# A change to a kernel

A Trainium2 kernel in raw Bass. Each change is traced through the code before it is run; then its result is given, and at the end why.

## The inputs

From the reference program:

~~~python
kernel_name = 'mk_flamingo_gated_d2_seqx_r8_0a5cc0'
~~~

The reference program's inputs, by name, type and shape:

~~~text
x: float32 [16, 64, 512]
ctx_4096: float32 [16, 64, 512]
mask_BxSxS2_ff0: float32 [16, 64, 64]
g_xattn: float32 [2]
g_ffn: float32 [2]
L0_xattn_wq: float32 [512, 4096]
L0_xattn_wk: float32 [512, 1024]
L0_xattn_wv: float32 [512, 1024]
L0_xattn_wo: float32 [4096, 512]
L0_ffn_Wg: float32 [1376, 512]
L0_ffn_Wu: float32 [1376, 512]
L0_ffn_Wd: float32 [512, 1376]
L1_xattn_Wq: float32 [64, 64]
L1_xattn_bq: float32 [64]
L1_xattn_Wk: float32 [64, 64]
L1_xattn_bk: float32 [64]
L1_xattn_Wv: float32 [64, 64]
L1_xattn_bv: float32 [64]
L1_ffn_W_base: float32 [512, 512]
L1_ffn_b_base: float32 [512]
L1_ffn_lora_A: float32 [16, 8, 512]
L1_ffn_lora_B: float32 [16, 512, 8]
L1_ffn_router_W: float32 [16, 512]
L1_ffn_router_b: float32 [16]
L1_ffn_domain_prior: float32 [16]
L1_ffn_active: int32 [4]
~~~

## The kernel

This version passes the check below. Parts that the changes do not touch are left out, as marked.

~~~python
from contextlib import ExitStack
import numpy as np
import concourse.bass as bass
from concourse import mybir
ALU = mybir.AluOpType
ACT = mybir.ActivationFunctionType
F32 = mybir.dt.float32
F32R = mybir.dt.float32r
BF16 = mybir.dt.bfloat16
I32 = mybir.dt.int32
AX_X = mybir.AxisListType.X
P = 128
B, S, D = 16, 64, 512
NT = B * S // P
DC = D // P
HQ, HKV, DH = 32, 8, 128
NPAIR = HQ // 2
UNITS = 2
UT = NT // UNITS
HALF = 512
EPS = 1e-5
# ... lines 22 to 24 left out
FGROUPS = [(0, 512), (512, 512), (1024, F - 1024)]
# ... lines 26 to 31 left out
def f32(ap):
    return ap.bitcast(F32)
# ... lines 34 to 44 left out
    def sb(self, name, shape, dt=F32, stack=None):
        return (stack or self.stack).enter_context(self.nc.sbuf_tensor(name, shape, dt))
    def ps(self, name, shape, dt=F32, stack=None):
        return (stack or self.stack).enter_context(self.nc.psum_tensor(name, shape, dt))
    def sem(self, name):
        return self.stack.enter_context(self.nc.semaphore(name))
def mm3(pe, out, a_hi, a_lo, b_hi, b_lo, first, last):
    pe.matmul(out, a_hi, b_hi, start=first, stop=False)
    pe.matmul(out, a_hi, b_lo, start=False, stop=False)
    return pe.matmul(out, a_lo, b_hi, start=False, stop=last)
def attention_block(cx, K, x_dram, ctx_dram, mask_dram, wq_dram, wk_dram, wv_dram, wo_dram, trig_dram,
                    ffn_dram):
    nc = cx.nc
    with ExitStack() as st:
        def sb(name, shape, dt=F32):
            return cx.sb(name, shape, dt, st)
# ... lines 61 to 63 left out
        wkv_raw = [area.take(f"wkv_raw{i}", [P, DC, DH]) for i in range(2)]
# ... lines 65 to 69 left out
        trig = sb("trig", [P, 2, S])
        wq_raw = sb("wq_raw", [P, 2, DC, 2 * DH])
        wq_hi = [sb(f"wq_hi{i}", [P, DC, 2 * DH], F32R) for i in range(2)]
        wq_lo = [sb(f"wq_lo{i}", [P, DC, 2 * DH], F32R) for i in range(2)]
        wo_raw = sb("wo_raw", [P, 2, 2, D])
        wo_hi = [sb(f"wo_hi{i}", [P, 2, D], F32R) for i in range(2)]
        wo_lo = [sb(f"wo_lo{i}", [P, 2, D], F32R) for i in range(2)]
# ... lines 77 to 79 left out
        vT = sb("vT", [P, HALF])
        v_nat = sb("v_nat", [P, NT, DH])
        rope_cos = sb("rope_cos", [P, 2, HALF])
        rope_swap = sb("rope_swap", [P, 2, HALF])
        prob = [sb(f"prob{i}", [P, UT, 2, S]) for i in range(2)]
        row_max = sb("row_max", [P, 2, 2 * UT])
        row_inv = sb("row_inv", [P, 2, 2 * UT])
# ... lines 87 to 94 stand in the diff
        stats = sb("stats", [P, NT, 6])
        meanvar = sb("meanvar", [P, NT, 2])
        rstd = sb("rstd", [P, NT])
        var_eps = sb("var_eps", [P, NT])
        bank = [cx.ps(f"bank{i}", [P, HALF], F32, st) for i in range(8)]
        proj, score, trans, av, wo_ps = bank[0:2], bank[2], bank[3], bank[4:6], bank[6:8]
        transB = [trans[:, q * 2 * P:(q + 1) * 2 * P].bitcast(BF16).rearrange("p (c n) -> p c n", c=DC) for q in range(2)]
        sem = cx.sem
        s_ctx_in = [sem(f"s_ctx_in{i}") for i in range(4)]
        s_x_in = [sem(f"s_x_in{i}") for i in range(4)]
        s_const_in = sem("s_const_in")
        s_wq_in = [sem(f"s_wq_in{i}") for i in range(2)]
        s_wo_in = [sem(f"s_wo_in{i}") for i in range(2)]
        s_wkv_in = [sem(f"s_wkv_in{i}") for i in range(2)]
        s_trig_in = sem("s_trig_in")
# ... lines 110 to 120 stand in the diff
        s_proj_read = sem("s_proj_read")
        s_vT = sem("s_vT")
        s_v = sem("s_v")
# ... lines 124 to 141 left out
        PIECES = [("w", w, r, 0, D, P if r < FT - 1 else FL) for w in range(2) for r in range(FT)]
# ... lines 143 to 150 left out
        def column(p):
            kind, w, r = PIECES[p][:3]
# ... lines 153 to 158 left out
        FIRST = [("k", 0), ("v", 0), ("k", 1), ("v", 1), ("q", 0, 0), ("q", 1, 0), ("q", 0, 1), ("q", 1, 1),
                 ("Q", 0, 0), ("Q", 1, 0), ("Q", 0, 1), ("Q", 1, 1)]
        LATER = [("k", 0), ("q", 0, 0), ("q", 1, 0), ("k", 1), ("q", 0, 1), ("q", 1, 1), ("v", 0),
                 ("Q", 0, 0), ("Q", 1, 0), ("v", 1), ("Q", 0, 1), ("Q", 1, 1)]
# ... lines 163 to 169 stand in the diff
            return ITEMS[G].index(tuple(item))
        SLOT_ITEMS = {(0, 0): [(0, p) for p in (7, 8, 9)], (0, 1): [(0, 10), (0, 11), (1, 0)],
                      (1, 0): [(1, p) for p in (1, 2, 3)], (1, 1): [(1, p) for p in (4, 5, 6)]}
        def slots(g, last):
            for jp in range(2):
                for u in range(UNITS):
                    ii = [(g + d, p) for d, p in SLOT_ITEMS[jp, u] if g + d < HKV and (g + d > 0 or p >= NLEAD)]
                    yield jp, u, 4 * g + 2 * jp + u, ii
        def v_of_slot(g, jp, u):
            if g > 0 and (jp, u) == (0, 0):
                return g, 0
            if g > 0 and (jp, u) == (0, 1):
                return g, 1
            return None
        def next_unit(jp, u):
            return (jp, u + 1) if u < UNITS - 1 else (1 - jp, 0)
        def run_groups(body):
            for g in range(HKV):
                body(g, g == HKV - 1)
        def run_slots(slot):
            for g in range(HKV):
                for s in slots(g, g == HKV - 1):
                    slot(g, g == HKV - 1, *s)
        NQP = 2
        block = st.enter_context(nc.Block())
        @block.sync
        def _(sp):
# ... lines 197 to 202 left out
            def load_wq(j, par):
                sp.dma_start(wq_raw[:, par], wq_v[:, :, bass.ds(j * 2 * DH, 2 * DH)]).then_inc(s_wq_in[par], 16)
            def load_wo(j, par):
                sp.dma_start(wo_raw[:, par], wo_v[:, bass.ds(j * 2, 2), :]).then_inc(s_wo_in[par], 16)
            def load_wkv(g, which):
                src = (wk_v, wv_v)[which][:, :, bass.ds(g * DH, DH)]
                sp.dma_start(wkv_raw[which][:, :, :], src).then_inc(s_wkv_in[which], 16)
            def load_ctx(i):
                sp.dma_start(ctx_nat[i // 2][:, 2 * (i % 2):2 * (i % 2) + 2, :], ctx_v[:, 2 * i:2 * i + 2, :]
                             ).then_inc(s_ctx_in[i], 16)
            def load_x(i):
# ... lines 214 to 223 stand in the diff
            load_wq(1, 1)
            load_wo(0, 0)
# ... lines 226 to 234 stand in the diff
                    else:
                        sp.wait_ge(s_p_quant, n_quant(p - 3) + 1)
                src = ffn_dram[w][r * P:r * P + rows, lo:lo + n]
                sp.dma_start(w_raw[p % 3][0:rows, 0:n], src).then_inc(s_p_in[p % 3], 16)
            def store_piece(p):
                kind, w, r, lo, n, rows = PIECES[p]
                if kind == "max":
# ... lines 242 to 244 left out
                if kind == "w":
# ... lines 246 to 248 left out
                k, kl, c0, cols = n // P, n % P, lo // P, slice(r * P, (r + 1) * P)
                sp.dma_start(K.T_dram[2][:, c0:c0 + k, cols], w_out[q % 2][:, 0:k, :]).then_inc(s_p_out[q % 2], 16)
                if kl:
                    sp.dma_start(K.T_dram[2][0:kl, c0 + k, cols], w_out[q % 2][0:kl, k, :]
                                 ).then_inc(s_p_out[q % 2], 16)
            def next_weights(m, u):
                g, jp = m // 2, m % 2
                if jp == 1 and u == 0 and g + 2 < HKV:
                    sp.wait_ge(s_wkv_lo, 2 * g + 4)
# ... lines 258 to 275 stand in the diff
                if (p := piece_at(V + 1)) is not None and p > 0:
                    load_piece(p)
                if (p := piece_at(V - 3)) is not None:
# ... lines 279 to 292 left out
            sp.wait_ge(s_proj, NI * (HKV - 1) + pos_of(HKV - 1, "v", 1) + 1)
# ... lines 294 to 298 left out
            sp.wait_ge(s_proj, NI * HKV)
            sp.wait_ge(s_p_row, 5 * 16)
            for dst, src in zip(K.W.row + [K.W.row_d], K.scale_dram):
                sp.dma_start(dst[:, :], src.partition_broadcast(P)).then_inc(K.s_w_in, 16)
            load_base(sp, K.raw1, K.a)
        @block.tensor
        def _(pe):
            pe.wait_ge(K.s_ident, 2)
            def transpose_tile(n):
                t = n % NT
                if n < NT:
                    pe.wait_ge(s_ctx_in[t // 2], 16)
# ... lines 311 to 330 stand in the diff
                    hf, w = ITEMS[G][pos][1], int(kind == "v")
                    wh, wl, ah, al = wkv_hi[w], wkv_lo[w], ctxT_hi, ctxT_lo
                    cols = slice(0, DH)
                else:
                    h, hf = ITEMS[G][pos][1:]
# ... lines 336 to 346 stand in the diff
                pe.wait_ge(s_rope, 2 * NR * G + 2 * max(ridx(G, pos_of(G, *i)) for i in need) + 2)
                if U > 0:
                    pe.wait_ge(s_soft, 5 * (U - 1) + 1)
                for n in range(2 * UT):
                    b = 2 * UT * u + n
                    mm = pe.matmul(score[:, n * S:(n + 1) * S], q_rope[jp][:, b], k_rope[:, b * S:(b + 1) * S],
                                   start=True, stop=True)
                mm.then_inc(s_score, 1)
            def v_transpose(G, hf, out):
                pos = pos_of(G, "v", hf)
                pe.wait_ge(s_proj_read, NI * G + pos + 1)
                for tl in range(UT):
                    mm = pe.transpose(out[:, tl * P:(tl + 1) * P], vT[:, tl * P:(tl + 1) * P], K.ident[:, :])
                mm.then_inc(s_vT, 1)
# ... lines 361 to 367 stand in the diff
                        pe.wait_ge(s_oT_hi, 2 * U + 2)
                    pe.wait_ge(s_acc, UT * U + tl + 1)
                    for h in range(2):
                        pe.matmul(out, oT_hi[:, tl, h], wo_hi[jp][:, h, :], start=(h == 0), stop=False)
                        pe.matmul(out, oT_hi[:, tl, h], wo_lo[jp][:, h, :], start=False, stop=False)
                    if tl == 0:
                        pe.wait_ge(s_oT_lo, 2 * U + 2)
                    for h in range(2):
                        mm = pe.matmul(out, oT_lo[:, tl, h], wo_hi[jp][:, h, :], start=False, stop=(h == 1))
                    mm.then_inc(s_wo, 1)
            def weight_transposes(p):
                if p is None or PIECES[p][0] == "max":
# ... lines 380 to 386 left out
                    mm = pe.transpose(transB[q % 2][0:wd, c, 0:rows], w_quant[q % 2][0:rows, c * P:c * P + wd],
                                      K.ident_b[0:rows, 0:rows])
                mm.then_inc(s_p_T, 1)
# ... lines 390 to 399 stand in the diff
            for n in range(UT + 2, NT):
                transpose_tile(n)
# ... lines 402 to 423 stand in the diff
                    output(U - 1)
                if (v := v_of_slot(g, jp, u)) is not None:
                    v_transpose(*v, proj[pos_of(v[0], "v", v[1]) % 2])
# ... lines 427 to 429 left out
                for tl in range(UT):
                    mm = pe.transpose(trans[:, tl * P:(tl + 1) * P], prob[u][:, tl], K.ident[:, :])
                mm.then_inc(s_probT, 1)
                if U < 2 * NPAIR - 1:
                    score_unit(g if (jp, u) != (1, UNITS - 1) else g + 1, *next_unit(jp, u))
# ... lines 435 to 453 left out
        def _(act):
            def wq_piece(par, nth, c):
                if c == 0:
                    act.wait_ge(s_wq_in[par], 16 * (nth + 1))
                act.copy(wq_hi[par][:, 2 * c:2 * c + 2, :], wq_raw[:, par, 2 * c:2 * c + 2, :]).then_inc(s_wq_hi, 1)
            def wo_piece(par, nth, c):
                if c == 0:
                    act.wait_ge(s_wo_in[par], 16 * (nth + 1))
                act.copy(wo_hi[par][:, c, :], wo_raw[:, par, c, :]).then_inc(s_wo_hi, 1)
            def wkv_piece(G, which):
                act.wait_ge(s_wkv_in[which], 16 * (G + 1))
                act.copy(wkv_hi[which][:, :, :], wkv_raw[which][:, :, :]).then_inc(s_wkv_hi, 1)
            def hi_tile(n):
                t = n % NT
                dst = ctxT_hi if n < NT else xnT_hi
                act.wait_ge(s_tr, n + 1)
                act.copy(dst[:, :, t * P:(t + 1) * P], bank[4 + n % 4][:, :].rearrange("p (c t) -> p c t", c=DC)
                         ).then_inc(s_tr_hi, 1)
            def evacuate(G, pos):
                bankp, stream = proj[pos % 2], NI * G + pos
                if ITEMS[G][pos][0] == "v":
                    act.wait_ge(s_proj, stream + 1)
                    act.copy(vT[:, :], bankp[:, :]).then_inc(s_proj_read, 1)
                else:
                    r = NR * G + ridx(G, pos)
                    act.wait_ge(s_cos, r + 1)
                    if r >= 2:
                        act.wait_ge(s_rope, 2 * r - 2)
                    rp = r % 2
                    act.copy(rope_swap[0:64, rp, :], bankp[64:128, :])
                    act.copy(rope_swap[64:128, rp, :], bankp[0:64, :]).then_inc(s_proj_read, 1)
            def v_copy(G, hf, src):
                act.wait_ge(s_vT, 2 * G + hf + 1)
                act.copy(v_nat[:, UT * hf:UT * hf + UT, :], src[:, :].rearrange("p (t d) -> p t d", t=UT)).then_inc(s_v, 1)
            def exp_unit(U):
                act.wait_ge(s_soft, 5 * U + 3)
                act.activation(prob[U % 2][:, :, :, :], prob[U % 2][:, :, :, :], ACT.Exp).then_inc(s_exp, 1)
# ... lines 491 to 535 stand in the diff
                    return
                act.wait_ge(s_p_scale, column(p) + 1)
                if kind == "d":
                    act.wait_ge(s_p_in[p % 3], 16 * (p // 3 + 1))
                raw = w_raw[p % 3][0:rows, 0:n]
                act.activation(raw, raw, ACT.Copy, bias=MAGIC, scale=w_inv[0:rows, column(p):column(p) + 1]
                               ).then_inc(s_p_shift, 1)
            def evict(p):
                kind, w, r, lo, n, rows = PIECES[p]
                if kind == "max":
# ... lines 546 to 555 left out
            def body(g, last):
                for jp, u, U, items in slots(g, last):
# ... lines 558 to 566 left out
                    act.copy(probT[:, :, :], trans[:, :].rearrange("p (t n) -> p t n", t=UT)).then_inc(s_probT_sb, 1)
# ... lines 568 to 581 left out
                    if (p := piece_at(2 * U - 1)) is not None:
                        evict(p)
                    for G, pos in items[1:]:
                        evacuate(G, pos)
            run_groups(body)
        @block.vector
        def _(dve):
            def lo_tile(n):
                t = n % NT
                hi, lo = (ctxT_hi, ctxT_lo) if n < NT else (xnT_hi, xnT_lo)
                dve.wait_ge(s_tr_hi, n + 1)
# ... lines 593 to 618 stand in the diff
                rp = r % 2
                dve.wait_ge(s_proj, NI * G + pos + 1)
                if r >= 2:
                    dve.wait_ge(s_rope, 2 * r - 2)
                dve.tensor_tensor(out=rope_cos[:, rp, :].rearrange("p (b s) -> p b s", s=S),
                                  in0=proj[pos % 2][:, :].rearrange("p (b s) -> p b s", s=S),
                                  in1=cos_b, op=ALU.mult).then_inc(s_cos, 1)
            def soft_first(U):
# ... lines 627 to 636 left out
                dve.tensor_tensor(out=pr, in0=pr, in1=row_max[:, u, :].unsqueeze(2).to_broadcast([P, n, S]),
                                  op=ALU.subtract).then_inc(s_soft, 1)
            def soft_sum(U):
# ... lines 640 to 642 left out
                dve.tensor_reduce(out=row_max[:, u, :], in_=pr, op=ALU.add, axis=AX_X).then_inc(s_soft, 1)
                dve.wait_ge(s_soft, 5 * U + 4)
                dve.reciprocal(row_inv[:, u, :], row_max[:, u, :]).then_inc(s_soft, 1)
            def accumulate(T, t):
# ... lines 647 to 671 stand in the diff
                kind, w, r, lo, n, rows = PIECES[p]
                if kind == "d":
                    return
                v, j = n_small(p), lo // HALF
                dve.wait_ge(s_p_in[p % 3], 16 * (p // 3 + 1))
                dve.tensor_reduce(out=w_amax[0:rows, j:j + 1], in_=w_raw[p % 3][0:rows, 0:n], op=ALU.max, axis=AX_X,
                                  apply_absolute_value=True).then_inc(s_p_amax, 1)
                v += 1
                if kind == "max":
                    if lo + n < F:
# ... lines 682 to 693 left out
            def to_int(p):
                kind, w, r, lo, n, rows = PIECES[p]
# ... lines 696 to 703 left out
            def slot(g, last, jp, u, U, items):
# ... lines 705 to 715 left out
                for par in range(2):
                    dve.tensor_tensor(out=oT_lo[:, :, :, par, :],
                                      in0=av[par][:, :].rearrange("p (t h q) -> p t h q", t=UT, h=2),
                                      in1=f32(oT_hi[:, :, :, par, :]), op=ALU.subtract).then_inc(s_oT_lo, 1)
# ... lines 720 to 734 left out
            for t in range(UT):
                dve.wait_ge(s_acc, UT * (2 * NPAIR - 2) + t + 3)
                dve.bn_stats(K.stats[:, t, :], K.x[:, t, :]).then_inc(s_x_stat, 1)
            for t in range(UT):
                dve.wait_ge(s_x_stat, t + 1)
                dve.bn_aggr(K.meanvar[:, t, :], K.stats[:, t, :]).then_inc(s_x_stat, 1)
            dve.wait_ge(s_x_stat, 2 * UT)
            dve.tensor_scalar(K.var_eps[:, 0:UT], K.meanvar[:, 0:UT, 1], EPS, None, ALU.add).then_inc(s_x_stat, 1)
# ... lines 743 to 745 left out
        def _(pool):
            def lo_piece(hi, lo, raw, s_hi, s_lo, value):
                pool.wait_ge(s_hi, value)
# ... lines 749 to 758 stand in the diff
                         2 * G + which + 1)
            def rotate(G, pos):
                it, r = ITEMS[G][pos], NR * G + ridx(G, pos)
                rp = r % 2
                sw = rope_swap[:, rp, :].rearrange("p (b s) -> p b s", s=S)
                pool.wait_ge(s_proj_read, NI * G + pos + 1)
                pool.tensor_tensor(out=sw, in0=sw, in1=sin_b, op=ALU.mult).then_inc(s_rope, 1)
                pool.wait_ge(s_rope, 2 * r + 1)
                if it[0] == "k":
                    dst = k_rope[:, it[1] * HALF:(it[1] + 1) * HALF].rearrange("p (b s) -> p b s", s=S)
                else:
                    dst = q_rope[int(it[0] == "Q")][:, it[2] * HALF // S:(it[2] + 1) * HALF // S, it[1], :]
                pool.tensor_tensor(out=dst, in0=rope_cos[:, rp, :].rearrange("p (b s) -> p b s", s=S), in1=sw,
                                   op=ALU.add
                                   ).then_inc(s_rope, 1)
            def normalise(U):
                u, n = U % 2, 2 * UT
                pr = prob[u][:, :, :, :].rearrange("p t b k -> p (t b) k")
                pool.wait_ge(s_soft, 5 * U + 5)
                pool.tensor_tensor(out=pr, in0=pr, in1=row_inv[:, u, :].unsqueeze(2).to_broadcast([P, n, S]),
# ... lines 779 to 785 stand in the diff
            pool.memset(K.ident[:, :], 0.0).then_inc(K.s_ident, 1)
            pool.wait_ge(K.s_ident, 1)
# ... lines 788 to 791 left out
            pool.memset(K.minus_half[:, :], -0.5).then_inc(K.s_ident, 1)
            pool.memset(K.log_eps[:, :], LOG_EPS).then_inc(K.s_ident, 1)
# ... lines 794 to 815 stand in the diff
                        wq_piece(jp, 2 * g + jp + 2, u)
                    if not last and jp == 0:
                        wkv_piece(g + 1, u)
                    if U < 2 * NPAIR - 1:
                        normalise(U + 1)
                    for k, (G, pos) in enumerate(items):
                        if ITEMS[G][pos][0] != "v":
                            rotate(G, pos)
                        if k == 0 and not (last and jp == 1):
                            wo_piece(1 - jp, 2 * g + jp + 1, u)
# ... lines 826 to 841 left out
    R, sb = Raw1(), area.take
# ... lines 843 to 851 left out
def load_block1(sp, W, R, a):
    def load(dst, src):
        sp.dma_start(dst, src).then_inc(R.s_in, 16)
# ... lines 855 to 870 left out
def tail_block(cx, K, W, W1, R, ctx_dram, out_dram):
    nc = cx.nc
    with ExitStack() as st:
        def sb(name, shape, dt=F32):
            return cx.sb(name, shape, dt, st)
# ... lines 876 to 896 left out
        base_hi, base_lo = (sb(f"l1_base_{n}", [P, DC, D], F32R) for n in ("hi", "lo"))
        low_hi, low_lo = (sb(f"l1_low_{n}", [P, DC, NLOW], F32R) for n in ("hi", "lo"))
# ... lines 899 to 910 left out
        stats, meanvar = sb("b_stats", [P, NT, 6]), sb("b_meanvar", [P, NT, 2])
        var_eps, rstd = sb("b_var_eps", [P, NT]), sb("b_rstd", [P, NT])
        xn = sb("b_xn", [P, D])
# ... lines 914 to 934 left out
        sem = cx.sem
# ... lines 936 to 958 left out
        s_stat, s_rstd, s_xn = sem("s_b_stat"), sem("s_b_rstd"), sem("s_b_xn")
# ... lines 960 to 970 left out
        def after(eng, s, value):
            if value > 0:
                eng.wait_ge(s, value)
        def bank_free(pe, *uses):
            for t, s, value in uses:
                if ok(t):
                    pe.wait_ge(s, value)
# ... lines 978 to 980 left out
        def _(pe):
# ... lines 982 to 986 left out
            def gate_mm(t, n):
                lo, w = FGROUPS[n]
# ... lines 989 to 995 left out
            def up_mm(t, n):
                lo, w = FGROUPS[n]
# ... lines 998 to 1023 left out
            def v_item(t):
                pe.wait_ge(s_xn, t + 1)
# ... lines 1026 to 1050 left out
            def attend(t, tb):
# ... lines 1052 to 1057 left out
                cols = slice(tb * P, (tb + 1) * P)
# ... lines 1059 to 1213 left out
        def _(dve):
            def front(t):
# ... lines 1216 to 1219 left out
                dve.tensor_scalar(f_xn[:, :], K.x[:, t, :], K.meanvar[:, t, 0:1], K.rstd[:, t:t + 1],
                                  ALU.subtract, ALU.mult).then_inc(s_f_xn, 1)
# ... lines 1222 to 1229 left out
                dve.tensor_scalar(x_half[i][:, :], x_scale[i][:, :], 0.5, None, ALU.mult).then_inc(s_front, 1)
            def scale_gate(t, n):
# ... lines 1232 to 1238 left out
                dve.scalar_tensor_tensor(out=gate[m % 2][:, 0:w], in0=gate_ps[:, 0:w], scalar=x_scale[t % 2][:, :],
                                         in1=W.row[0][:, lo:lo + w], op0=ALU.mult, op1=ALU.mult).then_inc(s_gate, 1)
            def scale_up(t, n):
# ... lines 1242 to 1244 left out
                dve.scalar_tensor_tensor(out=up[m % 2][:, 0:w], in0=up_ps[:, 0:w], scalar=x_half[t % 2][:, :],
                                         in1=W.row[1][:, lo:lo + w], op0=ALU.mult, op1=ALU.mult).then_inc(s_up, 1)
            def make_h(t, n):
# ... lines 1248 to 1252 left out
                dve.scalar_tensor_tensor(out=h[:, lo:lo + w], in0=tanh[m % 2][:, 0:w], scalar=1.0, in1=up[m % 2][:, 0:w],
                                         op0=ALU.add, op1=ALU.mult).then_inc(s_h, 1)
            def h_scales(t):
# ... lines 1256 to 1264 left out
                dve.tensor_tensor(out=h_gate[i][:, :], in0=h_scale[i][:, :], in1=K.gate[:, 2:3], op=ALU.mult).then_inc(s_hs, 1)
            def output(t):
                dve.wait_ge(s_down, t + 1)
                after(dve, s_add, t)
                dve.scalar_tensor_tensor(out=f_y[:, :], in0=gate_ps[:, :], scalar=h_gate[t % 2][:, :], in1=W.row_d[:, :],
                                         op0=ALU.mult, op1=ALU.mult).then_inc(s_out, 1)
            def statistics(t):
                dve.wait_ge(s_add, t + 1)
                dve.bn_stats(stats[:, t, :], K.x[:, t, :]).then_inc(s_stat, 1)
                dve.wait_ge(s_stat, 3 * t + 1)
                dve.bn_aggr(meanvar[:, t, :], stats[:, t, :]).then_inc(s_stat, 1)
                dve.wait_ge(s_stat, 3 * t + 2)
                dve.tensor_scalar(var_eps[:, t:t + 1], meanvar[:, t, 1:2], EPS, None, ALU.add).then_inc(s_stat, 1)
            def normalise(t):
                dve.wait_ge(s_rstd, t + 1)
                after(dve, s_v_ps, t)
                dve.tensor_scalar(xn[:, :], K.x[:, t, :], meanvar[:, t, 0:1], rstd[:, t:t + 1], ALU.subtract, ALU.mult
                                  ).then_inc(s_xn, 1)
            def lo_qk(t, par):
                dve.wait_ge(s_qk_hi[par], t + 1)
                dve.scalar_tensor_tensor(out=qk_lo[par][:, :], in0=misc_ps[:, :], scalar=W1.bias[:, :], in1=f32(qk_hi[par][:, :]),
                                         op0=ALU.add, op1=ALU.subtract).then_inc(s_qk_lo[par], 1)
            def add_v(t):
                dve.wait_ge(s_v_ps, t + 1)
                after(dve, s_av, 4 * t)
                dve.tensor_tensor(out=v[:, :, :], in0=misc_ps[:, :].rearrange("p (c n) -> p c n", c=DC),
                                  in1=W1.bv_row[:, :].unsqueeze(1).to_broadcast([P, DC, P]), op=ALU.add).then_inc(s_v, 1)
# ... lines 1292 to 1298 left out
            def residual(t):
# ... lines 1300 to 1303 left out
                dve.scalar_tensor_tensor(out=x3[i][:, :], in0=av_ps[:, :], scalar=K.gate[:, 1:2], in1=K.x[:, t, :],
                                         op0=ALU.mult, op1=ALU.add).then_inc(s_x3, 1)
                dve.wait_ge(s_x3, w + 1)
                dve.bn_stats(x3_stats[:, :], x3[i][:, :]).then_inc(s_x3, 1)
# ... lines 1308 to 1311 left out
                dve.tensor_scalar(x3_ve[:, :], x3_mv[:, 1:2], EPS, None, ALU.add).then_inc(s_x3, 1)
# ... lines 1313 to 1317 left out
            def x3_lo(t):
                dve.wait_ge(s_x3T_hi, t + 1)
                dve.tensor_tensor(out=x3T_lo[:, :, :], in0=y_ps[:, :].rearrange("p (c n) -> p c n", c=DC),
                                  in1=f32(x3T_hi[:, :, :]), op=ALU.subtract).then_inc(s_x3T_lo, 1)
            def route(t):
# ... lines 1323 to 1325 left out
                dve.tensor_tensor(out=logit[:, :], in0=y_ps[:, NZ:NLOW], in1=logit_row[:, :], op=ALU.add).then_inc(s_z, 1)
                dve.wait_ge(s_z, w + 1)
                dve.tensor_reduce(out=neg_lmax[:, :], in_=logit[:, :], op=ALU.max, axis=AX_X, negate=True).then_inc(s_z, 1)
            def route_end(t):
# ... lines 1330 to 1333 left out
                dve.tensor_scalar(alpha[:, :], logit[:, :], linv[:, :], None, ALU.mult).then_inc(s_z, 1)
                dve.wait_ge(s_z, w + 4)
                after(dve, s_zT, t)
                dve.tensor_tensor(out=z[:, :, :, :],
# ... lines 1338 to 1340 left out
                                  op=ALU.mult).then_inc(s_z, 1)
# ... lines 1342 to 1347 left out
            def finish(t):
# ... lines 1349 to 1352 left out
                dve.scalar_tensor_tensor(out=result[i][:, :], in0=y_ps[:, :], scalar=K.gate[:, 3:4], in1=x3[i][:, :],
                                         op0=ALU.mult, op1=ALU.add).then_inc(s_res, 1)
            def selection():
# ... lines 1356 to 1361 left out
                dve.tensor_scalar(act_neg[:, :], act_f[:, :], 0.0, float(E_ALL), ALU.is_lt, ALU.mult).then_inc(s_sel, 1)
                dve.wait_ge(s_sel, 4)
                dve.tensor_tensor(out=act_neg[:, :], in0=act_f[:, :], in1=act_neg[:, :], op=ALU.add).then_inc(s_sel, 1)
# ... lines 1365 to 1368 left out
                dve.scalar_tensor_tensor(out=want[:, :, :], in0=act_f[:, :].unsqueeze(2).to_broadcast([P, E_ACT, RANK]),
                                         scalar=float(RANK), in1=rank_f[:, :].unsqueeze(1).to_broadcast([P, E_ACT, RANK]),
                                         op0=ALU.mult, op1=ALU.add).then_inc(s_sel, 1)
# ... lines 1372 to 1377 left out
            def base_low_part(c):
                src = (r_ps[0], r_ps[1], eT_ps, av_ps)[c]
# ... lines 1380 to 1382 left out
            def low_low_part():
                dve.wait_ge(s_w_low_hi, 1)
                dve.tensor_tensor(out=low_lo[:, :, :], in0=y_ps[:, 0:DC * NLOW].rearrange("p (c n) -> p c n", c=DC),
                                  in1=f32(low_hi[:, :, :]), op=ALU.subtract).then_inc(s_w_low_lo, 1)
            def low_b_lo():
                dve.wait_ge(s_w_lowb_hi, 1)
                low = slice(P // 2, P)
                dve.scalar_tensor_tensor(out=low_b[low, :], in0=r_ps[0][low, :], scalar=LORA_SCALING, in1=f32(low_b[low, :]),
                                         op0=ALU.mult, op1=ALU.subtract).then_inc(s_w_lowb_lo, 1)
            def rest_of_weights():
# ... lines 1393 to 1396 left out
                dve.tensor_scalar(W1.base_row[:, :], W1.base_row[:, :], K.gate[:, 3:4], None, ALU.mult).then_inc(s_w_logit, 1)
            def late_statistics():
                for t in range(UT, NT):
                    dve.bn_stats(K.stats[:, t, :], K.x[:, t, :]).then_inc(s_late, 1)
                for k, t in enumerate(range(UT, NT)):
                    dve.wait_ge(s_late, k + 1)
                    dve.bn_aggr(K.meanvar[:, t, :], K.stats[:, t, :]).then_inc(s_late, 1)
                dve.wait_ge(s_late, 2 * UT)
                dve.tensor_scalar(K.var_eps[:, UT:NT], K.meanvar[:, UT:NT, 1], EPS, None, ALU.add).then_inc(s_late, 1)
# ... lines 1406 to 1494 left out
        def _(act):
# ... lines 1496 to 1565 left out
            def base_high_part(c):
                src = (r_ps[0], r_ps[1], eT_ps, av_ps)[c]
                act.wait_ge(s_w_baseT, c + 1)
                act.copy(base_hi[:, c, :], src[:, :]).then_inc(s_w_hi, 1)
# ... lines 1570 to 1657 left out
        def _(pool):
# ... lines 1659 to 1663 left out
            def add(t):
                pool.wait_ge(s_out, t + 1)
                pool.tensor_tensor(out=K.x[:, t, :], in0=f_y[:, :], in1=K.x[:, t, :], op=ALU.add).then_inc(s_add, 1)
            def std(t):
                pool.wait_ge(s_stat, 3 * t + 3)
                pool.tensor_tensor(out=rstd[:, t:t + 1], in0=var_eps[:, t:t + 1], in1=K.minus_half[:, 0:1], op=ALU.pow
                                   ).then_inc(s_rstd, 1)
            def weigh(t, n):
                m = NB * t + n
                pool.wait_ge(s_inv, m + 1)
                pool.tensor_tensor(out=e[m % 4][:, :], in0=e[m % 4][:, :], in1=inv_total[:, n:n + 1].to_broadcast([P, D]),
                                   op=ALU.mult).then_inc(s_w, 1)
# ... lines 1676 to 1678 left out
            def add_bias(t):
# ... lines 1680 to 1682 left out
                pool.tensor_tensor(out=x3[t % 2][:, :], in0=x3[t % 2][:, :], in1=W1.base_row[:, :], op=ALU.add).then_inc(s_x3b, 1)
# ... lines 1684 to 1692 left out
            def late_std():
                part = slice(UT, NT)
# ... lines 1695 to 1723 left out
        def _(sp):
# ... lines 1725 to 1730 left out
            def duplicate(t, par):
# ... lines 1732 to 1735 left out
                for dst, src in ((q_stack[i][par][lower, :], qk_hi[par][lower, :]),
# ... lines 1737 to 1740 left out
                    sp.dma_start(f32(dst), f32(src)).then_inc(s_dup[i][par], 16)
# ... lines 1742 to 1761 left out
    K.x = cx.sb("x_res", [P, NT, D])
    K.area_base = nc.sbuf_base
    cx.sb("area", [P, AREA])
    K.T_dram = [nc.dram_tensor(f"w_T_dram{i}", shape, BF16, kind="Internal").ap()
                for i, shape in enumerate([(P, DC, F), (P, DC, F), (P, FT, D)])]
    K.scale_dram = [nc.dram_tensor(f"w_scale_dram{i}", (n,), F32, kind="Internal").ap() for i, n in enumerate((F, F, D))]
    late = Area(nc, K.area_base, 4 * AREA)
    K.W, K.W1 = Keep(), Keep()
    K.W.T = [late.take(f"w_T{i}", [P, DC, F], BF16) for i in range(2)]
    K.W.T_d = late.take("wd_T", [P, FT, D], BF16)
    K.W1.base_row = late.take("l1_base_row", [P, D])
    K.W1.bv_row = late.take("l1_bv_row", [P, P])
    K.W1.bias = late.take("l1_bias", [P, 1])
    K.raw1_off = late.used
    K.raw1 = block1_raw(cx, late)
    K.raw1_end = late.used
    assert late.used <= 4 * (AREA - 2 * DC * B * S)
    late.used = 4 * (AREA - 2 * DC * B * S)
    K.W.row = [late.take(f"w_row{i}", [P, F]) for i in range(2)]
    K.W.row_d = late.take("wd_row", [P, D])
    K.raw1_base_off = late.used
    K.raw1.base = late.take("l1_raw_base", [P, DC, D])
    K.free_off = late.used
    K.s_w_in = cx.sem("s_w_in")
    K.stats, K.meanvar = cx.sb("f_stats", [P, NT, 6]), cx.sb("meanvar_ffn", [P, NT, 2])
    K.var_eps, K.rstd = cx.sb("f_var_eps", [P, NT]), cx.sb("f_rstd", [P, NT])
    K.ident = cx.sb("ident", [P, P])
    K.ident_b = cx.sb("ident_b", [P, P], BF16)
    K.minus_half = cx.sb("minus_half", [P, NT])
    K.log_eps = cx.sb("log_eps", [P, 1])
    K.gate = cx.sb("gate", [P, 4])
    K.s_ident = cx.sem("s_ident")
    K.s_gate_in = cx.sem("s_gate_in")
    K.s_gate = cx.sem("s_gate")
    K.gate_dram = (gx_dram, gf_dram)
def build(nc, a):
    with ExitStack() as stack:
        cx, K = Ctx(nc, stack), Keep()
        K.a = a
# ... lines 1801 to 1817 left out
    for name, value in [*inputs.items(), ("rope_table", rope_table())]:
# ... lines 1819 to 1824 left out
~~~

## The check

Each version is built for the chip and then run in the instruction-level simulator with its race detector on. The run must end, and the outputs must be finite and agree with the reference within bounds. A version can fail by a data race, a semaphore race, a deadlock, NaN or inf, wrong values, a read of memory that it has not written, or a refusal by the build. The simulator fills memory that was never written with NaN and refuses most reads of bytes that still belong to an earlier tile. The race detector takes semaphore waits and drains, with what follows from them, as order. Queue order serves between TensorE's matmuls and transposes, except in the row-tile case below; on another engine it does not order a compute instruction's write after an earlier compute instruction's read, whatever the distance. It also counts as data races, when nothing orders them, two engines on one PSUM bank and 32-partition quadrant, reads included; two matmuls from different row tiles of one tiling mode into one bank and quadrant; and two Pool instructions in which different Q7 cores both read or both write the same 16 partitions, the cores being counted from each operand's start partition. A wait on an engine's compute instruction covers its earlier compute instructions. Most reads of SBUF or PSUM bytes last written under another tensor's name are refused, padding included.

## Change 1, to the kernel above

~~~diff
--- before.py
+++ after.py
@@ -87,8 +87,8 @@
         probT = sb("probT", [P, UT, 2 * S])
         oT_hi = sb("oT_hi", [P, UT, 2, 2, S], F32R)
         oT_lo = sb("oT_lo", [P, UT, 2, 2, S], F32R)
-        xn = [sb(f"xn{i}", [P, D]) for i in range(2)]
-        w_raw = [xn[0], xn[1], sb("w_raw2", [P, D])]
+        xn = [sb(f"xn{i}", [P, D]) for i in range(3)]
+        w_raw = xn
         w_quant = [sb(f"w_quant{i}", [P, D], BF16) for i in range(2)]
         w_out = [sb(f"w_out{i}", [P, DC, P], BF16) for i in range(2)]
         w_amax, w_inv, w_scale = sb("w_amax", [P, NFG + 1]), sb("w_inv", [P, NSCALE]), sb("w_scale", [P, NSCALE])
@@ -110,11 +110,11 @@
         s_tr = sem("s_tr")
         s_tr_hi = sem("s_tr_hi")
         s_tr_lo = sem("s_tr_lo")
-        s_stat = sem("s_stat")
+        s_stat, s_var = sem("s_stat"), sem("s_var")
         s_rstd = sem("s_rstd")
         s_xn = sem("s_xn")
-        s_wq_hi, s_wq_lo = sem("s_wq_hi"), sem("s_wq_lo")
-        s_wo_hi, s_wo_lo = sem("s_wo_hi"), sem("s_wo_lo")
+        s_wq_hi, s_wq_lo = sem("s_wq_hi"), [sem(f"s_wq_lo{i}") for i in range(2)]
+        s_wo_hi, s_wo_lo = sem("s_wo_hi"), [sem(f"s_wo_lo{i}") for i in range(2)]
         s_wkv_hi, s_wkv_lo = sem("s_wkv_hi"), sem("s_wkv_lo")
         s_proj = sem("s_proj")
         s_cos = sem("s_cos")
@@ -163,7 +163,7 @@
         ITEMS = [FIRST] + [LATER] * (HKV - 1)
         NI = len(LATER)
         NR = sum(i[0] != "v" for i in LATER)
-        NLEAD = 8
+        NLEAD = 10
         def ridx(G, pos):
             return sum(i[0] != "v" for i in ITEMS[G][:pos])
         def pos_of(G, *item):
@@ -214,10 +214,9 @@
                 sp.dma_start(K.x[:, 2 * i:2 * i + 2, :], x_v[:, 2 * i:2 * i + 2, :]).then_inc(s_x_in[i], 16)
             for i in range(4):
                 load_ctx(i)
-            load_x(0)
-            load_x(1)
+            for i in range(3):
+                load_x(i)
             load_wq(0, 0)
-            load_x(2)
             load_x(3)
             for h in range(2):
                 sp.dma_start(mask[h * S:(h + 1) * S], mask_dram.rearrange("b q k -> q b k")).then_inc(s_const_in, 16)
@@ -226,9 +225,9 @@
             load_wo(1, 1)
             def load_piece(p):
                 kind, w, r, lo, n, rows = PIECES[p]
-                if p < 2:
+                if p < 3:
                     sp.wait_ge(s_tr, 2 * NT)
-                elif p >= 3:
+                else:
                     freed = PIECES[p - 3]
                     if freed[0] == "max":
                         sp.wait_ge(s_p_amax, n_small(p - 3) + 1)
@@ -258,18 +257,18 @@
                     for which in range(2):
                         load_wkv(g + 2, which)
                 if u == 3 and m + 4 < NPAIR:
-                    sp.wait_ge(s_wq_lo, NQP * (m + 3))
+                    sp.wait_ge(s_wq_lo[m % 2], NQP * (m // 2 + 2))
                     load_wq(m + 4, m % 2)
                 if u == 3 and m + 3 < NPAIR:
-                    sp.wait_ge(s_wo_lo, NQP * (m + 2))
+                    sp.wait_ge(s_wo_lo[(m + 1) % 2], NQP * ((m + 1) // 2 + 1))
                     load_wo(m + 3, (m + 3) % 2)
             sp.wait_ge(s_wkv_lo, 2)
             for which in range(2):
                 load_wkv(1, which)
             for j in range(2):
-                sp.wait_ge(s_wq_lo, NQP * (j + 1))
+                sp.wait_ge(s_wq_lo[j], NQP)
                 load_wq(j + 2, j)
-            sp.wait_ge(s_wo_lo, NQP)
+            sp.wait_ge(s_wo_lo[0], NQP)
             load_wo(2, 0)
             load_piece(0)
             for V in range(4 * NPAIR):
@@ -311,20 +310,20 @@
                     src = ctx_nat[t // 4][:, t % 4, :]
                 else:
                     pe.wait_ge(s_xn, t + 1)
-                    src = xn[t % 2][:, :]
+                    src = xn[t % 3][:, :]
                 if n >= UT:
                     pe.wait_ge(s_tr_lo, n - UT + 1)
                 for c in range(DC):
                     mm = pe.transpose(bank[4 + n % 4][:, c * P:(c + 1) * P], src[:, c * P:(c + 1) * P], K.ident[:, :])
                 mm.then_inc(s_tr, 1)
-            def item(G, pos):
+            def item(G, pos, part=None):
                 kind, out, stream = ITEMS[G][pos][0], proj[pos % 2], NI * G + pos
                 if stream >= 2:
                     pe.wait_ge(s_proj_read, stream - 1)
                 if G > 0 and ITEMS[G][pos - 2][0] == "v":
                     pe.wait_ge(s_v, 2 * G + ITEMS[G][pos - 2][1] + 1)
                 if kind in "qQ":
-                    pe.wait_ge(s_wq_lo, NQP * (2 * G + (kind == "Q") + 1))
+                    pe.wait_ge(s_wq_lo[int(kind == "Q")], NQP * (G + 1))
                 else:
                     pe.wait_ge(s_wkv_lo, 2 * G + (1 if kind == "k" else 2))
                 if kind in "kv":
@@ -336,11 +335,13 @@
                     par = int(kind == "Q")
                     wh, wl, ah, al = wq_hi[par], wq_lo[par], xnT_hi, xnT_lo
                     cols = slice(h * DH, (h + 1) * DH)
-                tok = slice(hf * HALF, (hf + 1) * HALF)
+                lo, n = (0, HALF) if part is None else (part * HALF // 2, HALF // 2)
+                tok = slice(hf * HALF + lo, hf * HALF + lo + n)
                 for c in range(DC):
-                    mm = mm3(pe, out[:, :], wh[:, c, cols], wl[:, c, cols], ah[:, c, tok], al[:, c, tok],
+                    mm = mm3(pe, out[:, lo:lo + n], wh[:, c, cols], wl[:, c, cols], ah[:, c, tok], al[:, c, tok],
                              c == 0, c == DC - 1)
-                mm.then_inc(s_proj, 1)
+                if part != 0:
+                    mm.then_inc(s_proj, 1)
             def score_unit(G, jp, u):
                 U = 4 * G + 2 * jp + u
                 need = [("q", 1, u), ("k", u)] if jp == 0 else [("Q", 1, u)]
@@ -361,7 +362,7 @@
             def output(U):
                 jp = U // UNITS % 2
                 if U % UNITS == 0:
-                    pe.wait_ge(s_wo_lo, NQP * (U // UNITS + 1))
+                    pe.wait_ge(s_wo_lo[jp], NQP * (U // (2 * UNITS) + 1))
                 for tl in range(UT):
                     out = wo_ps[tl % 2][:, :]
                     if tl == 0:
@@ -390,10 +391,11 @@
             def evicted(p):
                 if p is not None and PIECES[p][0] != "max":
                     pe.wait_ge(s_p_ev, n_quant(p) + 1)
-            for n in range(UT):
-                transpose_tile(n)
-            pe.wait_ge(s_tr_lo, UT)
-            item(0, 0)
+            for part in range(2):
+                for n in range(2):
+                    transpose_tile(2 * part + n)
+                pe.wait_ge(s_tr_lo, 2 * part + 2)
+                item(0, 0, part)
             for n in range(UT, UT + 2):
                 transpose_tile(n)
             item(0, 1)
@@ -402,22 +404,22 @@
             pe.wait_ge(s_tr_lo, NT)
             item(0, 2)
             v_transpose(0, 0, trans)
-            item(0, 3)
             for n in range(NT, NT + UT):
                 transpose_tile(n)
+            item(0, 3)
             pe.wait_ge(s_tr_lo, NT + UT)
             item(0, 4)
             pe.wait_ge(s_v, 1)
             v_transpose(0, 1, trans)
-            for n in range(NT + UT, NT + UT + 2):
-                transpose_tile(n)
             item(0, 5)
-            for n in range(NT + UT + 2, 2 * NT):
+            for n in range(NT + UT, 2 * NT):
                 transpose_tile(n)
             pe.wait_ge(s_tr_lo, 2 * NT)
             item(0, 6)
+            item(0, 7)
             score_unit(0, 0, 0)
-            item(0, 7)
+            item(0, 8)
+            item(0, 9)
             pe.wait_ge(s_v, 2)
             def slot(g, last, jp, u, U, items):
                 if U > 0:
@@ -491,45 +493,41 @@
             def load(dst, src, s):
                 act.dma_start(dst, src).then_inc(s, 16)
             load(wkv_raw[0][:, :, :], wk_dram.rearrange("(c p) n -> p c n", p=P)[:, :, 0:DH], s_wkv_in[0])
+            load(wkv_raw[1][:, :, :], wv_dram.rearrange("(c p) n -> p c n", p=P)[:, :, 0:DH], s_wkv_in[1])
+            load(trig[:, :, :], trig_dram, s_trig_in)
             for k in range(2):
                 load(K.gate[:, 2 * k:2 * k + 2], K.gate_dram[k].partition_broadcast(P), K.s_gate_in)
-            load(trig[:, :, :], trig_dram, s_trig_in)
-            load(wkv_raw[1][:, :, :], wv_dram.rearrange("(c p) n -> p c n", p=P)[:, :, 0:DH], s_wkv_in[1])
+            wkv_piece(0, 0)
+            for n in range(UT):
+                hi_tile(n)
+            wkv_piece(0, 1)
+            for n in range(UT, NT):
+                hi_tile(n)
             act.wait_ge(K.s_gate_in, 32)
             act.activation(K.gate[:, :], K.gate[:, :], ACT.Tanh).then_inc(K.s_gate, 1)
-            hi_tile(0)
-            hi_tile(1)
-            wkv_piece(0, 0)
-            hi_tile(2)
-            hi_tile(3)
-            wkv_piece(0, 1)
-            hi_tile(4)
-            hi_tile(5)
             evacuate(0, 0)
-            hi_tile(6)
-            hi_tile(7)
             evacuate(0, 1)
-            evacuate(0, 2)
-            v_copy(0, 0, trans)
             for c in range(NQP):
                 wq_piece(0, 0, c)
-            evacuate(0, 3)
+            v_copy(0, 0, trans)
             for n in range(NT, NT + UT):
                 hi_tile(n)
+            evacuate(0, 2)
+            evacuate(0, 3)
+            for c in range(NQP):
+                wq_piece(1, 0, c)
             evacuate(0, 4)
             v_copy(0, 1, trans)
-            for n in range(NT + UT, NT + UT + 2):
+            for n in range(NT + UT, 2 * NT):
                 hi_tile(n)
             evacuate(0, 5)
-            for n in range(NT + UT + 2, 2 * NT):
-                hi_tile(n)
-            for c in range(NQP):
-                wq_piece(1, 0, c)
-            evacuate(0, 6)
-            exp_unit(0)
             for c in range(NQP):
                 wo_piece(0, 0, c)
+            evacuate(0, 6)
             evacuate(0, 7)
+            exp_unit(0)
+            evacuate(0, 8)
+            evacuate(0, 9)
             def shift(p):
                 kind, w, r, lo, n, rows = PIECES[p]
                 if kind == "max":
@@ -593,26 +591,25 @@
                 dve.tensor_tensor(out=lo[:, :, t * P:(t + 1) * P],
                                   in0=bank[4 + n % 4][:, :].rearrange("p (c t) -> p c t", c=DC),
                                   in1=f32(hi[:, :, t * P:(t + 1) * P]), op=ALU.subtract).then_inc(s_tr_lo, 1)
-            def statistics(tiles, done):
-                for t in tiles:
-                    dve.wait_ge(s_x_in[t // 2], 16)
-                    dve.bn_stats(stats[:, t, :], K.x[:, t, :]).then_inc(s_stat, 1)
+            def bn(t):
+                dve.wait_ge(s_x_in[t // 2], 16)
+                dve.bn_stats(stats[:, t, :], K.x[:, t, :]).then_inc(s_stat, 1)
+            def aggregate(tiles, done):
                 for k, t in enumerate(tiles):
-                    dve.wait_ge(s_stat, done + k + 1)
+                    dve.wait_ge(s_stat, t + 1 + (UT + 1 if t >= UT + 2 else 0))
                     dve.bn_aggr(meanvar[:, t, :], stats[:, t, :]).then_inc(s_stat, 1)
-                dve.wait_ge(s_stat, done + 2 * len(tiles))
+                dve.wait_ge(s_stat, done)
                 part = slice(tiles[0], tiles[-1] + 1)
-                dve.tensor_scalar(var_eps[:, part], meanvar[:, part, 1], EPS, None, ALU.add).then_inc(s_stat, 1)
-            def normalise_tiles(tiles):
-                for t in tiles:
-                    dve.wait_ge(s_rstd, t // UT + 1)
-                    if t >= 2:
-                        dve.wait_ge(s_tr, NT + t - 1)
-                    dve.tensor_scalar(xn[t % 2][:, :], K.x[:, t, :], meanvar[:, t, 0:1], rstd[:, t:t + 1],
-                                      ALU.subtract, ALU.mult).then_inc(s_xn, 1)
-                    if t > tiles[0]:
-                        lo_tile(NT + t - 1)
-                lo_tile(NT + tiles[-1])
+                dve.tensor_scalar(var_eps[:, part], meanvar[:, part, 1], EPS, None, ALU.add).then_inc(s_var, 1)
+            def normalise_tile(t):
+                dve.wait_ge(s_rstd, t // UT + 1)
+                if t >= 3:
+                    dve.wait_ge(s_tr, NT + t - 2)
+                dve.tensor_scalar(xn[t % 3][:, :], K.x[:, t, :], meanvar[:, t, 0:1], rstd[:, t:t + 1],
+                                  ALU.subtract, ALU.mult).then_inc(s_xn, 1)
+            def split(raw, hi, lo, s_hi, s_lo, value):
+                dve.wait_ge(s_hi, value)
+                dve.tensor_tensor(out=lo, in0=raw, in1=f32(hi), op=ALU.subtract).then_inc(s_lo, 1)
             cos_b = trig[:, 0, :].unsqueeze(1).to_broadcast([P, HALF // S, S])
             def times_cos(G, pos):
                 r = NR * G + ridx(G, pos)
@@ -647,25 +644,44 @@
                 dve.wait_ge(s_wo, T + 1)
                 dve.scalar_tensor_tensor(out=K.x[:, t, :], in0=wo_ps[t % 2][:, :], scalar=K.gate[:, 0:1],
                                          in1=K.x[:, t, :], op0=ALU.mult, op1=ALU.add).then_inc(s_acc, 1)
-            for n in range(UT + 2):
+            for n in range(NT):
                 lo_tile(n)
             dve.wait_ge(s_trig_in, 16)
             times_cos(0, 0)
-            for n in range(UT + 2, NT):
-                lo_tile(n)
-            statistics(range(0, UT), 0)
+            for t in range(UT):
+                bn(t)
+            aggregate(range(0, UT), 2 * UT)
+            for t in range(UT, UT + 2):
+                bn(t)
+            for t in range(3):
+                normalise_tile(t)
             times_cos(0, 2)
-            normalise_tiles(range(0, UT))
-            statistics(range(UT, NT), 2 * UT + 1)
+            normalise_tile(3)
+            for t in range(UT):
+                lo_tile(NT + t)
+            for t in range(UT + 2, NT):
+                bn(t)
+            aggregate(range(UT, NT), 2 * NT)
             times_cos(0, 4)
-            normalise_tiles(range(UT, UT + 2))
+            for t in range(UT, UT + 3):
+                normalise_tile(t)
             times_cos(0, 5)
-            normalise_tiles(range(UT + 2, NT))
+            lo_tile(NT + UT)
+            normalise_tile(NT - 1)
+            for t in range(UT + 1, NT):
+                lo_tile(NT + t)
+            for c in range(NQP):
+                part = slice(2 * c, 2 * c + 2)
+                split(wq_raw[:, 1, part, :], wq_hi[1][:, part, :], wq_lo[1][:, part, :], s_wq_hi, s_wq_lo[1], NQP + c + 1)
             times_cos(0, 6)
+            for c in range(NQP):
+                split(wo_raw[:, 0, c, :], wo_hi[0][:, c, :], wo_lo[0][:, c, :], s_wo_hi, s_wo_lo[0], c + 1)
+            times_cos(0, 7)
             dve.wait_ge(s_const_in, 32)
             soft_first(0)
+            times_cos(0, 8)
             soft_sum(0)
-            times_cos(0, 7)
+            times_cos(0, 9)
             dve.wait_ge(K.s_gate, 1)
             dve.sem_inc(s_acc, 2)
             def find_scale(p):
@@ -749,10 +765,10 @@
                 pool.tensor_tensor(out=lo, in0=raw, in1=f32(hi), op=ALU.subtract).then_inc(s_lo, 1)
             def wq_piece(par, j, c):
                 part = slice(2 * c, 2 * c + 2)
-                lo_piece(wq_hi[par][:, part, :], wq_lo[par][:, part, :], wq_raw[:, par, part, :], s_wq_hi, s_wq_lo,
+                lo_piece(wq_hi[par][:, part, :], wq_lo[par][:, part, :], wq_raw[:, par, part, :], s_wq_hi, s_wq_lo[par],
                          NQP * j + c + 1)
             def wo_piece(par, j, c):
-                lo_piece(wo_hi[par][:, c, :], wo_lo[par][:, c, :], wo_raw[:, par, c, :], s_wo_hi, s_wo_lo,
+                lo_piece(wo_hi[par][:, c, :], wo_lo[par][:, c, :], wo_raw[:, par, c, :], s_wo_hi, s_wo_lo[par],
                          NQP * j + c + 1)
             def wkv_piece(G, which):
                 lo_piece(wkv_hi[which][:, :, :], wkv_lo[which][:, :, :], wkv_raw[which][:, :, :], s_wkv_hi, s_wkv_lo,
@@ -779,7 +795,7 @@
                                    op=ALU.mult).then_inc(s_prob, 1)
             def inverse_std(half):
                 part = slice(half * UT, (half + 1) * UT)
-                pool.wait_ge(s_stat, (half + 1) * (2 * UT + 1))
+                pool.wait_ge(s_var, half + 1)
                 pool.tensor_tensor(out=rstd[:, part], in0=var_eps[:, part], in1=K.minus_half[:, part], op=ALU.pow
                                    ).then_inc(s_rstd, 1)
             sin_b = trig[:, 1, :].unsqueeze(1).to_broadcast([P, HALF // S, S])
@@ -794,22 +810,18 @@
             for which in range(2):
                 wkv_piece(0, which)
             pool.wait_ge(K.s_ident, 5)
+            inverse_std(0)
+            for c in range(NQP):
+                wq_piece(0, 0, c)
             pool.wait_ge(s_trig_in, 16)
             rotate(0, 0)
-            inverse_std(0)
             rotate(0, 2)
-            for c in range(NQP):
-                wq_piece(0, 0, c)
             inverse_std(1)
-            rotate(0, 4)
-            rotate(0, 5)
-            for c in range(NQP):
-                wq_piece(1, 1, c)
-            rotate(0, 6)
+            for pos in (4, 5, 6, 7):
+                rotate(0, pos)
             normalise(0)
-            for c in range(NQP):
-                wo_piece(0, 0, c)
-            rotate(0, 7)
+            for pos in (8, 9):
+                rotate(0, pos)
             def body(g, last):
                 for jp, u, U, items in slots(g, last):
                     if not last:
~~~

### Trace

1. The diff, hunk by hunk.
- `xn` grows from two to three buffers; `w_raw = xn`, so the separate `w_raw2` name goes. Total size is unchanged.
- `s_var` is added; `s_wq_lo` and `s_wo_lo` become pairs by parity.
- `NLEAD` 8 -> 10.
- SP: order of the x loads; `load_piece` waits on `s_tr` for p < 3; waits on the paired semaphores.
- PE: `xn[t % 3]`; `item` takes `part`; indexed waits; a reordered lead with items 8 and 9 in it.
- ACT: reordered loads and lead, with `evacuate(0, 8)` and `evacuate(0, 9)`.
- DVE: `bn`, `aggregate`, `normalise_tile`, `split`; lead splits of wq parity 1 and wo parity 0.
- Pool: indexed semaphores; `inverse_std` on `s_var`; lead without `wq_piece(1, 1, c)` and `wo_piece(0, 0, c)`, with rotates 8 and 9.

2. Split item: does part 1 harm part 0? `item(0, 0, part)` writes columns 0..255, then 256..511 of `proj[0]`, each with c == 0 as `start`. By the Trainium skill's PSUM page, the second start clears the bits of the whole bank but not the data. Part 0 has already issued its last matmul, and nothing accumulates into it again. `if part != 0:` leaves one `s_proj` increment, so the count stays right.

3. `xn` reuse by three. `normalise_tile(3)` writes `xn[0]` after `dve.wait_ge(s_tr, NT + t - 2)` = 9, which is transpose n = 8, the reader of tile 0. t = 7 waits for 13, which is n = 12, the reader of tile 4 in `xn[1]`. Both are exact. The weight loads into `xn[0..2]` wait for `s_tr` 16, after every transpose has read.

4. `s_stat`: does `aggregate` wait for the right bn_stats? bn 0..3 make 4, aggr 0..3 make 8, bn 4 and 5 make 10, bn 6 and 7 make 12, and the second aggr makes 16. Waits for t = 0..3 are 1..4, fine. Waits for t = 6 and 7 are 12 and 13, covering bn 6 (11th) and bn 7 (12th). For t = 4 the wait is 5, while bn 4 is the 9th increment. Is that a same-engine race? In between, DVE runs `lo_tile(8)`, which waits for `s_tr_hi` 9. That follows PE's transpose after `s_xn` 1, and `normalise_tile(0)` is issued after bn 4 and bn 5. A wait on an engine's compute instruction covers its earlier compute instructions, so the chain DVE -> PE -> ACT -> DVE orders both. `s_var` reaches 1 and 2 after the two `var_eps` writes, matching `half + 1`.

5. Lead progress. PE item(0, 2) needs `s_proj_read` 1, from ACT's `evacuate(0, 0)`, which needs `s_cos` 1; DVE gives that after eight lo_tiles. PE issues tiles 6 and 7 (the range from `UT + 2`) before item 2. Tiles 8..11 need `s_xn`; DVE normalises 0..2, then `times_cos(0, 2)` needs `s_proj` 3, already issued by PE ahead of those transposes. Item 4 needs `s_wq_lo[0]` 2, which Pool gives before its rotates. `times_cos(0, 5)` has r = 3 and needs `s_rope` 4, i.e. rotate(0, 2); that runs. Item 8 needs `s_wq_lo[1]` 2: ACT writes the hi halves before `evacuate(0, 4)`, and DVE `split` waits for `s_wq_hi` 3 and 4. `soft_sum(0)` comes after `times_cos(0, 8)`, which has r = 6 and needs `s_rope` 10, through rotate pos 6; Pool does that before `normalise(0)`. The lead drains, with `s_wo_lo[0]` = 2 from DVE and `s_wo_lo[1]` = 0.

6. Removed lead work and the slot generator. `SLOT_ITEMS[0, 0]` is pieces 7, 8, 9 at d = 0, filtered by `(g + d > 0 or p >= NLEAD)`. With `NLEAD` 8, slot (g 0, jp 0, u 0) held 8 and 9. With 10 it holds nothing. Slot (0, 1) still holds 10, 11 and (1, 0). So one non-last slot now has an empty `items`. What hangs on a non-empty list?

7. Pool's slot has
`for k, (G, pos) in enumerate(items):` ... `if k == 0 and not (last and jp == 1):` `wo_piece(1 - jp, 2 * g + jp + 1, u)`.
The call is inside the loop. At U = 0 the loop runs zero times, so `wo_piece(1, 1, 0)` is never issued. At U = 1 it runs `wo_piece(1, 1, 1)`, waiting for `s_wo_hi` 2*1 + 1 + 1 = 4. ACT's slot lines for wo are left out. If ACT also loses its piece, `s_wo_hi` is 3 and Pool stops here. If ACT keeps it, Pool proceeds and `s_wo_lo[1]` becomes 1.

8. Consumer. `output(2)`, jp = 1, `pe.wait_ge(s_wo_lo[jp], NQP * (U // (2 * UNITS) + 1))` = 2, is called at the start of PE's slot U = 3 by `output(U - 1)`. With the value at 1 it blocks. Can a later increment rescue it? U = 2 and 3 have jp = 1, so Pool's pieces go to parity 0. The next parity 1 piece is `wo_piece(1, 3, 0)` at U = 4. Before that, Pool at U = 3 runs `normalise(4)`, which waits for `s_soft` 25. That needs the score of unit 4, which PE issues in slot 3, behind the blocked `output(2)`. The cycle PE -> Pool -> PE closes. SP's `load_wo(3, 1)` likewise waits for `s_wo_lo[1]` 2.

9. Could a left-out line supply the piece? Pool lines 826 to 841 are not printed. In the version before, the only empty lists were those of last, jp = 1, where no wo piece is wanted, so nothing required such a line there. The printed call is the only one seen.

10. Remaining places. The pairs for wq add up: `s_wq_lo[1]` has 2 in the lead, and `wq_piece(jp, 2 * g + jp + 2, u)` stands outside the items loop. DVE `split` reads SBUF operands all starting at partition 0, legal for the engine. `vT` is rewritten by `evacuate(0, 3)` after `v_copy(0, 0)` waited for `s_vT` 1.

11. Weighing. The lead looks sound; the statistics wait is low but covered. The lost `wo_piece(1, 1, 0)` is certain on every schedule, and either reading of ACT's hidden lines ends in a stop, before any output is complete. Forecast: the run hangs with PE at `output(2)` or, if ACT dropped its half too, with Pool first in slot 1.

Verdict before the run: it deadlocks (chance of passing: 5 in 100).

### Result

The version deadlocked.

~~~text
DeadlockException: Deadlock detected!
simulate(): machine quiescent with 20 timeline(s) still parked — deadlock:
  core 0 I-113: parked on SemWait { wait: SyncWait { sync_type: semaphore, id: 133, ant_name: Some("s_wo_lo1"), wait_mode: sem_ge_imm, wait_value: Some(2), wait_reg: None }, receive_overhead_ns: 0 }
  core 0 I-4082: parked on SemWait { wait: SyncWait { sync_type: semaphore, id: 137, ant_name: Some("s_cos"), wait_mode: sem_ge_imm, wait_value: Some(13), wait_reg: None }, receive_overhead_ns: 4 }
  core 0 I-5110: parked on SemWait { wait: SyncWait { sync_type: semaphore, id: 153, ant_name: Some("s_p_in0"), wait_mode: sem_ge_imm, wait_value: Some(32), wait_reg: None }, receive_overhead_ns: 7 }
  core 0 I-6292: parked on SemWait { wait: SyncWait { sync_type: semaphore, id: 138, ant_name: Some("s_proj_read"), wait_mode: sem_ge_imm, wait_value: Some(15), wait_reg: None }, receive_overhead_ns: 35 }
[cut]
~~~

## Trying a fix

Steps 7 and 8 found it: `s_wo_lo1` needs 2, SP's `load_wo(3, 1)` value too. The `s_p_in0` wait for 32 is likely its consequence, piece 3 unloaded. The message is cut. Pool must supply `wo_piece(1, 1, 0)` with `items` empty; `NLEAD = 10` can stay.

~~~diff
--- before.py
+++ after.py
@@ -836,4 +836,6 @@
                         if k == 0 and not (last and jp == 1):
                             wo_piece(1 - jp, 2 * g + jp + 1, u)
+                    if not items and not (last and jp == 1):
+                        wo_piece(1 - jp, 2 * g + jp + 1, u)
             run_groups(body)
             pool.wait_ge(s_x_stat, 2 * UT + 1)
~~~

Only slot U = 0 takes the new branch, so `s_wo_lo[1]` reaches 2 after slot 1 and every later count is unchanged. The call waits for `s_wo_hi` 3; ACT likely supplies that in slot 0, since the printed waits lie beyond slot 1. Nothing has read `wo_lo[1]` yet, so the write is free of an earlier reader. The remaining risk is a race in the reordered lead or a left-out line that the stop hid. Chance of passing: 85 in 100.

The patched version passed the check.

The patched version passes, so the missing `wo_piece(1, 1, 0)` was the fault; it was not run on a chip. The patch cures it and gives up nothing of the change. One call outside the items loop would do too. "the printed waits lie beyond slot 1" is false of `s_wo_lo1` 2, due in slot 1; `rotate(1, 2)` is in slot U = 2. ACT's supply in slot 0 was a guess at left-out lines.

## Why change 1 failed

The rule comes from the code: a `wait_ge` passes only once the increments have brought its semaphore to the value that it names. Before change 1, `NLEAD` 8 left items 8 and 9 in slot (0, 0, 0), so `k == 0` occurred in every slot that wanted a wo piece. A chip would hang too, since the increment is absent from the program and the later ones of `s_wo_lo1` lie behind the stop (not run).

The trace in hindsight. Steps 6 and 7 decided it: the emptied slot and the wo call inside the items loop. Step 8 has the right missing increment but likely a wrong stop: "Pool at U = 3 runs `normalise(4)`" and "The cycle PE -> Pool -> PE closes". The wait for `s_proj_read` 15 = 12 + 2 + 1 is likely Pool's `rotate(1, 2)` in slot U = 2, short of U = 3; the chain likely runs from SP through DVE and ACT to Pool. Step 11's PE at `output(2)` appears in no line that must be PE's. Step 7's fork rested on left-out ACT lines. Pool's likely having passed U = 1, with its wait for `s_wo_hi` 4, suggests that ACT kept its piece, and the pass of the patched version, whose new call waits for `s_wo_hi` 3, agrees. No second fault showed.

To carry over. When a constant that filters a per-slot work list changes, look for a list that becomes empty and for work hung on its first element. Count that work's increments against the fixed waits on other engines.
